# Gated first-layer and multi-head second-layer cross-attention with residual and layer norm

A Trainium2 kernel in raw Bass, and a series of changes to it. Each change is traced through the code, then its result is given.

The kernel handles four batches: `batch(0, False)` is written out, and the rest run in a `Fori` loop on the PE, scalar, vector and Pool engines, while the sync engine moves data. Each batch starts with a `head` that builds the batch's operands and the gated first layer, while finishing tiles 6 and 7 of the batch before. Eight steps follow in which `scores`, `s_bias`, `exp`, `normalise`, `pT`, `pv` and `ln_stats` form a pipeline over 128-row tiles. Matmul operands are split into a high part (scalar engine) and a low part (vector engine) for `three_pass`. The eight PSUM banks are shared by the phases, and cumulative semaphore counts order the handovers.

## The inputs

The reference program's inputs, by name, type and shape:

~~~text
x: float32 [4, 1024, 256]
ctx_1024: float32 [4, 77, 256]
fside_Bx16xSxS2_0: float32 [4, 16, 1024, 77]
L0_xattn_Wq: float32 [256, 256]
L0_xattn_bq: float32 [256]
L0_xattn_Wk: float32 [256, 256]
L0_xattn_bk: float32 [256]
L0_xattn_Wv: float32 [256, 256]
L0_xattn_bv: float32 [256]
L0_xattn_W1: float32 [256, 256]
L0_xattn_b1: float32 [256]
L0_xattn_W2: float32 [256, 256]
L0_xattn_b2: float32 [256]
L0_xattn_W3: float32 [256, 256]
L0_xattn_b3: float32 [256]
L0_xattn_gamma: float32 [1]
L1_xattn_wq: float32 [256, 1024]
L1_xattn_bq: float32 [1024]
L1_xattn_wk: float32 [256, 1024]
L1_xattn_bk: float32 [1024]
L1_xattn_wv: float32 [256, 1024]
L1_xattn_bv: float32 [1024]
L1_xattn_wo: float32 [1024, 256]
L1_xattn_bo: float32 [256]
L1_xattn_ln_g: float32 [256]
L1_xattn_ln_b: float32 [256]
~~~

## The kernel

This version passes the check below. Parts that the changes do not touch are left out, as marked.

~~~python
from contextlib import ExitStack
import concourse.bass as bass
from concourse import mybir
F32 = mybir.dt.float32
F32R = mybir.dt.float32r
ALU = mybir.AluOpType
ACT = mybir.ActivationFunctionType
AX = mybir.AxisListType
P = 128
NB, SEQ, D = 4, 1024, 256
KEYS, HEADS, DK = 77, 16, 64
DC = D // P
TILES = SEQ // P
GROUP = 4
GROUPS = TILES // GROUP
PAIRS = HEADS // 2
HK = HEADS * KEYS
HKP = -(-HK // P) * P
CH = HKP // P
PW = 2 * KEYS
AK = NB * KEYS
BANK = 512
SCORE_PAIRS = [(0, 3), (3, 6), (6, 8)]
SCORE_COLS = [(a * PW, b * PW) for a, b in SCORE_PAIRS]
PT_FILLS = [(0, 4), (4, 8), (8, 10)]
PT_BANK = [0, 1, 0]
HALVES = [(0, HEADS // 2), (HEADS // 2, HEADS)]
SLOTS = 4
YSLOTS = 4
VSTRIDE = P + PW
VWIDTH = P + PAIRS * VSTRIDE
SCALE = DK ** -0.5
EPS = 1e-6
VO_FILLS = CH // 2
VO_IN_STEP = [range(0, 3), range(3, VO_FILLS)]
assert SCALE == 0.125 and CH == PT_FILLS[-1][1]
C_BK0, C_BV0, C_BQ0, C_BQ1, C_BK1, C_BV1 = 0, 2, 4, 6, 14, 22
NCOLS = 30
R_BV0, R_B1, R_B2, R_B3, R_LNG, R_LNB = range(6)
def build(nc, x, xT, cT, fside, wq0, wk0T, wv0T, w1T, w2T, w3T, wqT, wk, wv, wo, cols, rows, bo, gamma, ident_in, out):
    x_v = x.rearrange("(b g i p) d -> p b g i d", b=NB, g=GROUPS, i=GROUP)
# ... lines 42 to 44 left out
    with ExitStack() as ctx:
        def sb(name, shape, dt=F32):
            return ctx.enter_context(nc.sbuf_tensor(name, shape, dt))
        def sem(name):
            return ctx.enter_context(nc.semaphore(name))
# ... lines 50 to 106 left out
        cT_sb = rb1[:, 0:DC * AK].rearrange("p (c n) -> p c n", c=DC)
        bias_rows = blk_k[:, 0:4 * D].rearrange("p (r d) -> p r d", r=4)
        bq0_rep = rb1[:, DC * AK:DC * AK + DC * P].rearrange("p (c n) -> p c n", c=DC)
        ps = [ctx.enter_context(nc.psum_tensor(f"bank{i}", [P, BANK], F32)) for i in range(8)]
        S_BANK, T_BANK, O_BANK, E_BANK, X_BANK = ps[0:3], ps[3:5], ps[5], ps[6], ps[7]
        L0_BANK = [E_BANK, X_BANK]
        X1T_BANK = [O_BANK, T_BANK[1]]
        ld_ctx, ld_w0, ld_wkv, ld_w123, ld_vec, ld_w1 = (sem(f"ld_{n}") for n in ("ctx", "w0", "wkv", "w123", "vec", "w1"))
        f_loaded = [sem(f"f_loaded{i}") for i in range(SLOTS)]
        xT_loaded = sem("xT_loaded")
        x_loaded = [sem(f"x_loaded{g}") for g in range(GROUPS)]
        out_stored = [sem(f"out_stored{i}") for i in range(YSLOTS)]
        consts_set, wsum_ready, su_filled, su_act, su_dve = (sem(n) for n in ("consts_set", "wsum_ready", "su_filled", "su_act", "su_dve"))
        vvs_step, pads_set = sem("vvs_step"), sem("pads_set")
        vvs_chain, pool_chain = sem("vvs_chain"), sem("pool_chain")
        energy_filled, g_filled, rb_filled, attnT_filled = (sem(n) for n in ("energy_filled", "g_filled", "rb_filled", "attnT_filled"))
# ... lines 123 to 126 left out
        blk_v_ready, e_biased, negmax0_ready, rsum0_ready, g_lo_ready = (sem(n) for n in ("blk_v_ready", "e_biased", "negmax0_ready", "rsum0_ready", "g_lo_ready"))
        rb1_ready, aT_lo_ready, gated, x1T_lo_ready, vo_lo_ready = (sem(n) for n in ("rb1_ready", "aT_lo_ready", "gated", "x1T_lo_ready", "vo_lo_ready"))
        s_biased, negmax_ready, rsum_ready, pT_lo_ready = (sem(n) for n in ("s_biased", "negmax_ready", "rsum_ready", "pT_lo_ready"))
        y_summed, y_stats, y_meanvar, var_ready, y_normed = (sem(n) for n in ("y_summed", "y_stats", "y_meanvar", "var_ready", "y_normed"))
        attn_ready, x1_ready, f_biased, probs_ready = (sem(n) for n in ("attn_ready", "x1_ready", "f_biased", "probs_ready"))
        rstd_ready, y_scaled, y_final = (sem(n) for n in ("rstd_ready", "y_scaled", "y_final"))
        def f_slot(s, a=0, b=HK):
            return fs[:, (s % SLOTS) * HKP + a:(s % SLOTS) * HKP + b]
        SETUP = ([("kT0", i, "act") for i in range(DC)] + [("vT0", i, "dve") for i in range(DC)]
                 + [kv for j in range(PAIRS) for kv in (("kh", j, "act"), ("vh", j, "dve"))]
                 + [("m", i, "act") for i in range(DC)] + [("rb0", 0, "dve")] + [("vvs", b, "dve") for b in range(NB)])
        N_SETUP = len(SETUP)
        N_PADS_EARLY, N_PADS = 5, 9
        HEAD_WEIGHTS_USED = 2 * DC + 2 * PAIRS
        def evacuated(i):
            who = SETUP[i][2]
            return (su_act if who == "act" else su_dve), sum(w == who for _, _, w in SETUP[:i + 1])
        block = ctx.enter_context(nc.Block())
        @block.sync
# ... lines 146 to 157 left out
            def batch(b, first, last):
                if not first:
                    store(b - 1, 5)
                    store(b - 1, 6)
                    sp.wait_ge(y_summed, b * TILES)
                    load_x(b, 1)
                    store(b - 1, 7)
                for s in range(TILES):
                    if s >= 2:
                        sp.wait_ge(pT_filled, 3 * (b * TILES + s - 1))
                        if s + 2 < TILES:
                            load_f(b, s + 2)
                        elif not last:
                            load_f(b + 1, s + 2 - TILES)
                    elif s + 2 < TILES:
                        if not first:
                            sp.wait_ge(pT_filled, 3 * (b * TILES + s - 1))
                        load_f(b, s + 2)
                    if s == 0 and not last:
                        sp.wait_ge(energy_filled, GROUPS * (b + 1))
                        load_xT(b + 1)
                    if s >= 3:
                        store(b, s - 3)
                    if s == 6 and not last:
                        sp.wait_ge(y_summed, b * TILES + 4)
                        load_x(b + 1, 0)
# ... lines 184 to 209 left out
        def _(pe):
# ... lines 211 to 215 left out
            def setup():
                pe.wait_ge(ld_ctx, 16)
                pe.wait_ge(ld_w0, 48)
                for i, (what, n, _) in enumerate(SETUP):
                    if i >= 8:
                        pe.wait_ge(*evacuated(i - 8))
                    dst = ps[i % 8]
                    if what == "kh" and n == 0:
                        pe.wait_ge(ld_wkv, 32)
                    if what == "m" and n == 0:
                        pe.wait_ge(*evacuated(DC - 1))
                    if what == "rb0":
                        pe.wait_ge(consts_set, 1)
                    if what == "vvs" and n == 0:
                        pe.wait_ge(*evacuated(2 * DC - 1))
                        pe.wait_ge(wsum_ready, 2)
                    for c in range(DC):
                        first, last = c == 0, c == DC - 1
                        if what == "kT0":
                            ins = mm(dst[:, 0:AK], wk0_sb[:, c, n * P:(n + 1) * P], cT_sb[:, c, :], start=first, stop=last)
                        elif what == "vT0":
                            ins = mm(dst[:, 0:AK], wv0_sb[:, c, n * P:(n + 1) * P], cT_sb[:, c, :], start=first, stop=last)
                        elif what == "kh":
                            ins = mm(dst[:, 0:AK], wk_sb[:, c, n * P:(n + 1) * P], cT_sb[:, c, :], start=first, stop=last)
                        elif what == "vh":
                            ins = mm(dst[:, 0:AK], wv_sb[:, c, n * P:(n + 1) * P], cT_sb[:, c, :], start=first, stop=last)
                        elif what == "m":
                            ins = mm(dst[:, 0:AK], wq0_sb[:, c, n * P:(n + 1) * P], kT0[:, c, :], start=first, stop=last)
                        elif what == "rb0":
                            ins = mm(dst[:, 0:AK], bq0_rep[:, c, :], kT0[:, c, :], start=first, stop=last)
                        elif what == "vvs":
                            ins = mm(dst[0:KEYS, 0:D], cT_sb[:, c, n * KEYS:(n + 1) * KEYS], wv0_sb[:, c, :], start=first, stop=last)
                    if what == "vvs":
                        for c in range(DC):
                            ins = mm(dst[0:KEYS, D:2 * D], vT0[:, c, n * KEYS:(n + 1) * KEYS], wsum[:, c * D:(c + 1) * D],
                                     start=c == 0, stop=c == DC - 1)
                    ins.then_inc(su_filled, 1)
            def energy(b, g, prev):
                if prev:
                    pe.wait_ge(gated, b * TILES - 1 + g)
                for i in range(GROUP):
                    for c in range(DC):
# ... lines 258 to 284 left out
            def l0_out(b, i):
                if i < 2:
                    pe.wait_ge(aT_lo_ready, b * GROUPS + i + 1)
                else:
                    pe.wait_ge(gated, b * TILES + i - 1)
                v = bass.ds(b * BANK, BANK)
                three_pass(L0_BANK[i % 2][:, :], aT_hi[:, i, :], aT_lo[:, i, :], vvs_hi[:, v], vvs_lo[:, v], True, True).then_inc(l0_filled, 1)
            def x1T(b, i, prev):
                pe.wait_ge(x1_ready, b * TILES + i + 1)
                if i >= 2:
                    pe.wait_ge(x1T_lo_ready, b * TILES + i - 1)
                elif prev and i == 0:
                    pe.wait_ge(y_summed, b * TILES)
                elif prev:
                    pe.wait_ge(pT_lo_ready, 3 * b * TILES - 1)
                for c in range(DC):
                    ins = nc.tensor.transpose(X1T_BANK[i % 2][:, c * P:(c + 1) * P], xrow[:, i * D + c * P:i * D + (c + 1) * P], ident[:, :])
                ins.then_inc(x1T_filled, 1)
            def vo_fill(b, n, prev):
                if n == 0:
                    pe.wait_ge(blk_v_ready, b + 1)
                    if prev:
                        pe.wait_ge(pT_lo_ready, 3 * b * TILES)
                elif n == 1:
                    pe.wait_ge(x1T_lo_ready, (b + 1) * TILES)
                else:
                    pe.wait_ge(vo_lo_ready, b * VO_FILLS + n - 1)
                for half in range(2):
                    c = 2 * n + half
                    dst = T_BANK[n % 2][:, half * D:(half + 1) * D]
                    pairs = [pr for pr in range(PAIRS) if pr * PW < (c + 1) * P and (pr + 1) * PW > c * P]
                    for pr in pairs:
                        at = P + pr * VSTRIDE + c * P - pr * PW
                        ins = mm(dst, blk_v[:, at:at + P], wo_sb[:, pr, :], start=pr == pairs[0], stop=c > 0 and pr == pairs[-1])
                    if c == 0:
                        ins = mm(dst, sel_h0[:, :], bo_sb[:, :], start=False, stop=True)
                ins.then_inc(vo_filled, 1)
            def scores(b, s, k, first_tile_of_batch):
                if k == 0:
                    pe.wait_ge(x1T_lo_ready, b * TILES + s + 1)
                if first_tile_of_batch:
                    pe.wait_ge(rb1_ready, 3 * b + k + 1)
                    if k == 0:
                        pe.wait_ge(g_lo_ready, (b + 1) * 6)
                else:
                    pe.wait_ge(s_biased, 3 * (b * TILES + s) - 2 + k)
                a, e = SCORE_COLS[k]
                for c in range(DC):
                    ins = three_pass(S_BANK[k][:, 0:e - a], x1T_hi[:, s, c * P:(c + 1) * P], x1T_lo[:, s, c * P:(c + 1) * P],
                                     g_hi[:, c, a:e], g_lo[:, c, a:e], c == 0, c == DC - 1)
                ins.then_inc(scores_filled, 1)
            def pT(b, s, k):
                at = 3 * (b * TILES + s)
                if k < 2:
                    pe.wait_ge(probs_ready, 2 * (b * TILES + s) + k + 1)
                if k == 2:
                    pe.wait_ge(pT_lo_ready, at + 1)
                elif s == 0 and k == 0:
                    pe.wait_ge(vo_lo_ready, (b + 1) * VO_FILLS)
                elif s > 0:
                    pe.wait_ge(pT_lo_ready, at - (0 if k == 0 else 1))
                c0, c1 = PT_FILLS[k]
                for c in range(c0, c1):
                    ins = nc.tensor.transpose(T_BANK[PT_BANK[k]][:, (c - c0) * P:(c - c0 + 1) * P],
                                              f_slot(s, c * P, (c + 1) * P), ident[:, :])
                ins.then_inc(pT_filled, 1)
            def pv(b, s, k):
                pe.wait_ge(pT_lo_ready, 3 * (b * TILES + s) + k + 1)
                if k == 0 and s == 0:
                    pe.wait_ge(x1T_lo_ready, (b + 1) * TILES)
                elif k == 0:
                    pe.wait_ge(y_summed, b * TILES + s)
                c0, c1 = PT_FILLS[k]
                for c in range(c0, c1):
                    ins = three_pass(O_BANK[:, 0:D], pt_hi[:, c, :], pt_lo[:, c, :], vo_hi[:, c, :], vo_lo[:, c, :], c == 0, c == CH - 1)
                if k == 2:
                    ins.then_inc(out_filled, 1)
            def head(b, prev, cur):
                if cur:
                    pe.wait_ge(xT_loaded, 16 * (b + 1))
                    energy(b, 0, prev)
                    energy(b, 1, prev)
                if prev:
                    pT(b - 1, 6, 0)
                    pT(b - 1, 6, 1)
                if cur:
                    pe.wait_ge(blk_k_ready, b + 1)
                    for n in range(3):
                        g_fill(b, n, prev)
                if prev:
                    pT(b - 1, 6, 2)
                if cur:
                    for n in range(3, 6):
                        g_fill(b, n, prev)
                if prev:
                    for k in range(3):
                        pv(b - 1, 6, k)
                if cur:
                    attnT(b, 0)
                if prev:
                    pT(b - 1, 7, 0)
                    pT(b - 1, 7, 1)
                if cur:
                    rb_fill(b, 0)
                    rb_fill(b, 1)
                if prev:
                    pT(b - 1, 7, 2)
                if cur:
                    rb_fill(b, 2)
                    attnT(b, 1)
                if prev:
                    for k in range(3):
                        pv(b - 1, 7, k)
                if cur:
                    for i in range(TILES):
                        l0_out(b, i)
                        if i:
                            x1T(b, i - 1, prev)
                    x1T(b, TILES - 1, prev)
            def batch(b, prev):
                head(b, prev, True)
                for s in range(TILES):
                    if s < 2:
                        for k in range(3):
                            scores(b, s, k, s == 0)
                        for n in VO_IN_STEP[s]:
                            vo_fill(b, n, prev)
                        continue
                    pT(b, s - 2, 0)
                    scores(b, s, 0, False)
                    pT(b, s - 2, 1)
                    scores(b, s, 1, False)
                    pT(b, s - 2, 2)
                    pv(b, s - 2, 0)
                    scores(b, s, 2, False)
                    pv(b, s - 2, 1)
                    pv(b, s - 2, 2)
            setup()
            for who, i in (("act", 0), ("dve", 0)):
                last = max(n for n in range(N_SETUP) if SETUP[n][2] == who)
                pe.wait_ge(*evacuated(last))
            pe.wait_ge(vvs_step, 3 * NB)
            pe.wait_ge(pads_set, N_PADS)
            pe.wait_ge(ld_w1, 32)
            batch(0, False)
            with pe.Fori(1, NB) as b:
                batch(b, True)
            head(NB, True, False)
        @block.scalar
        def _(act):
            copy = nc.scalar.copy
            act.dma_start(ident[:, :], ident_in).then_inc(ld_vec, 16)
            act.dma_start(cols_sb[:, :], cols).then_inc(ld_vec, 16)
            act.dma_start(small[:, 0:1], gamma.partition_broadcast(P)).then_inc(ld_vec, 16)
            act.dma_start(bias_rows, rows[R_BV0:R_B3 + 1, :].partition_broadcast(P)).then_inc(ld_vec, 16)
            act.dma_start(ln_gb[:, :, :], rows[R_LNG:R_LNB + 1, :].partition_broadcast(P)).then_inc(ld_vec, 16)
            act.dma_start(bo_sb[:, :], bo).then_inc(ld_vec, 16)
            def setup():
                act.wait_ge(ld_vec, 96)
                for c in range(DC):
                    ins = copy(bq0_rep[:, c, :], cols_sb[:, C_BQ0 + c:C_BQ0 + c + 1].broadcast_to([P, P]))
                ins.then_inc(consts_set, 1)
                for pr in range(PAIRS):
                    copy(bq_rep[:, pr, :], cols_sb[:, C_BQ1 + pr:C_BQ1 + pr + 1].broadcast_to([P, P]))
                act.wait_ge(pads_set, N_PADS_EARLY)
                for i, (what, n, who) in enumerate(SETUP):
                    src = ps[i % 8][:, 0:AK]
                    if what == "vvs":
                        act.wait_ge(vvs_step, 3 * n + 1)
                        copy(vvs_hi[0:KEYS, n * BANK:(n + 1) * BANK], vvs_raw[0:KEYS, :]).then_inc(vvs_step, 1)
                        continue
                    if who != "act":
                        continue
                    act.wait_ge(su_filled, i + 1)
                    if what == "kT0":
                        ins = nc.scalar.activation(kT0[:, n, :], src, ACT.Identity, bias=cols_sb[:, C_BK0 + n:C_BK0 + n + 1])
                    elif what == "kh":
                        if n == 0:
                            act.wait_ge(wsum_ready, 1)
                        ins = nc.scalar.activation(kh_all[:, n, :], src, ACT.Identity, bias=bk8[:, n:n + 1], scale=SCALE)
                    else:
                        ins = copy(m_all[:, n, 0:AK], src)
                    ins.then_inc(su_act, 1)
            def blk_k_copy(b, prev):
                if prev:
                    act.wait_ge(rb_filled, 3 * b)
                view = blk_k[:, :].rearrange("p (r n) -> p r n", r=PAIRS)
                copy(view[0:DK, :, 0:KEYS], kh_all[0:DK, :, bass.ds(b * KEYS, KEYS)])
                copy(view[DK:P, :, KEYS:PW], kh_all[DK:P, :, bass.ds(b * KEYS, KEYS)]).then_inc(blk_k_ready, 1)
            def g_split(b, n):
                c, k = n // 3, n % 3
                a, e = SCORE_COLS[k]
                act.wait_ge(g_filled, b * 6 + n + 1)
                copy(g_hi[:, c, a:e], S_BANK[k][:, 0:e - a]).then_inc(g_hi_ready, 1)
            def vo_split(b, n):
                act.wait_ge(vo_filled, b * VO_FILLS + n + 1)
                copy(vo_hi[:, 2 * n:2 * n + 2, :].rearrange("p c n -> p (c n)"), T_BANK[n % 2][:, :]).then_inc(vo_hi_ready, 1)
            def exp0(b, g):
                act.wait_ge(negmax0_ready, b * GROUPS + g + 1)
                for i in range(g * GROUP, (g + 1) * GROUP):
                    e = attn[:, i * P:i * P + KEYS]
                    ins = nc.scalar.activation(e, e, ACT.Exp, bias=negmax0[:, i:i + 1], accum_out=sums0[:, i:i + 1])
                ins.then_inc(exp0_done, 1)
            def aT_split(b, g):
                act.wait_ge(attnT_filled, b * GROUPS + g + 1)
                copy(aT_hi[:, g * GROUP:(g + 1) * GROUP, :].rearrange("p i n -> p (i n)"), L0_BANK[g][:, :]).then_inc(aT_hi_ready, 1)
            def tanh(b, i):
                act.wait_ge(l0_filled, b * TILES + i + 1)
                nc.scalar.activation(th[:, i % 2, :], L0_BANK[i % 2][:, D:2 * D], ACT.Tanh, scale=0.5).then_inc(tanh_ready, 1)
            def x1T_split(b, i):
                act.wait_ge(x1T_filled, b * TILES + i + 1)
                copy(x1T_hi[:, i, :], X1T_BANK[i % 2][:, 0:D]).then_inc(x1T_hi_ready, 1)
            def pT_split(b, s, k):
                c0, c1 = PT_FILLS[k]
                act.wait_ge(pT_filled, 3 * (b * TILES + s) + k + 1)
                copy(pt_hi[:, c0:c1, :].rearrange("p c n -> p (c n)"), T_BANK[PT_BANK[k]][:, 0:(c1 - c0) * P]).then_inc(pT_hi_ready, 1)
            def exp(b, s, h0, h1):
                if h0 == 0:
                    act.wait_ge(negmax_ready, b * TILES + s + 1)
                for h in range(h0, h1):
                    e = f_slot(s, h * KEYS, (h + 1) * KEYS)
                    ins = nc.scalar.activation(e, e, ACT.Exp, bias=negmax[:, s % 2, h:h + 1], accum_out=sums[:, s % 2, h:h + 1])
                    if h + 1 in (HALVES[0][1], HALVES[1][1]):
                        ins.then_inc(exp_done, 1)
            def head(b, prev, cur):
                if cur:
                    blk_k_copy(b, prev)
                if prev:
                    pT_split(b - 1, 6, 0)
                    pT_split(b - 1, 6, 1)
                    exp(b - 1, 7, 0, 2)
                if cur:
                    for n in range(3):
                        g_split(b, n)
                if prev:
                    pT_split(b - 1, 6, 2)
                if cur:
                    exp0(b, 0)
                    for n in range(3, 6):
                        g_split(b, n)
                if prev:
                    exp(b - 1, 7, 2, 16)
                if cur:
                    exp0(b, 1)
                    aT_split(b, 0)
                if prev:
                    for k in range(3):
                        pT_split(b - 1, 7, k)
                if cur:
                    aT_split(b, 1)
                    for i in range(TILES):
                        tanh(b, i)
                        if i:
                            x1T_split(b, i - 1)
                    x1T_split(b, TILES - 1)
            def batch(b, prev):
                head(b, prev, True)
                for s in range(TILES):
                    if s == 0:
                        for n in VO_IN_STEP[0]:
                            vo_split(b, n)
                        continue
                    if s == 1:
                        exp(b, 0, 0, HALVES[0][1])
                        for n in VO_IN_STEP[1]:
                            vo_split(b, n)
                        exp(b, 0, HALVES[1][0], HEADS)
                        continue
                    pT_split(b, s - 2, 0)
                    exp(b, s - 1, 0, 2)
                    pT_split(b, s - 2, 1)
                    exp(b, s - 1, 2, 5)
                    pT_split(b, s - 2, 2)
                    exp(b, s - 1, 5, HEADS)
            setup()
            act.wait_ge(su_dve, 2 * DC // 2 + PAIRS)
            act.wait_ge(pads_set, N_PADS)
            batch(0, False)
            with act.Fori(1, NB) as b:
                batch(b, True)
            head(NB, True, False)
        @block.vector
        def _(dve):
            v = nc.vector
            def setup():
                dve.wait_ge(ld_vec, 96)
                v.tensor_scalar(bk8[:, :], cols_sb[:, C_BK1:C_BK1 + PAIRS], SCALE, None, ALU.mult).then_inc(wsum_ready, 1)
                v.tensor_scalar(small[:, 0:1], small[:, 0:1], 0.5, None, ALU.mult).then_inc(vvs_chain, 1)
                v.tensor_tensor(bias_rows[:, 1, :], bias_rows[:, 1, :], bias_rows[:, 2, :], ALU.add).then_inc(vvs_chain, 1)
                dve.wait_ge(vvs_chain, 2)
                v.tensor_tensor(bias_rows[:, 1, :], bias_rows[:, 1, :], bias_rows[:, 3, :], ALU.add).then_inc(vvs_chain, 1)
                v.tensor_scalar(bias_rows[:, 0, :], bias_rows[:, 0, :], small[:, 0:1], None, ALU.mult).then_inc(vvs_chain, 1)
                dve.wait_ge(ld_w123, 48)
                v.tensor_tensor(wsum, w123[:, 0, :], w123[:, 1, :], ALU.add).then_inc(vvs_chain, 1)
                dve.wait_ge(vvs_chain, 5)
                dve.wait_ge(pads_set, N_PADS_EARLY)
                v.tensor_tensor(wsum, wsum, w123[:, 2, :], ALU.add).then_inc(wsum_ready, 1)
                for i, (what, n, who) in enumerate(SETUP):
                    if who != "dve":
                        continue
                    src = ps[i % 8][:, 0:AK]
                    dve.wait_ge(su_filled, i + 1)
                    if what == "vT0":
                        ins = v.tensor_scalar(vT0[:, n, :], src, cols_sb[:, C_BV0 + n:C_BV0 + n + 1], None, ALU.add)
                    elif what == "vh":
                        ins = v.tensor_scalar(vh_all[:, n, :], src, cols_sb[:, C_BV1 + n:C_BV1 + n + 1], None, ALU.add)
                    elif what == "rb0":
                        ins = v.tensor_copy(rb0[:, :], src)
                    else:
                        if n:
                            dve.wait_ge(vvs_step, 3 * n)
                        v.scalar_tensor_tensor(out=vvs_raw[0:KEYS, 0:D], in0=ps[i % 8][0:KEYS, 0:D], scalar=small[0:KEYS, 0:1],
                                               in1=bias_rows[0:KEYS, 0, :], op0=ALU.mult, op1=ALU.add).then_inc(su_dve, 1)
                        v.tensor_tensor(vvs_raw[0:KEYS, D:2 * D], ps[i % 8][0:KEYS, D:2 * D], bias_rows[0:KEYS, 1, :],
                                        ALU.add).then_inc(vvs_step, 1)
                        dve.wait_ge(vvs_step, 3 * n + 2)
                        v.tensor_tensor(vvs_lo[0:KEYS, n * BANK:(n + 1) * BANK], vvs_raw[0:KEYS, :],
                                        vvs_hi[0:KEYS, n * BANK:(n + 1) * BANK], ALU.subtract).then_inc(vvs_step, 1)
                        continue
                    ins.then_inc(su_dve, 1)
            def blk_v_copy(b, prev):
                if prev:
                    dve.wait_ge(vo_filled, b * VO_FILLS)
                view = blk_v[:, P:].rearrange("p (r n) -> p r n", r=PAIRS)
                v.tensor_copy(view[0:DK, :, 0:KEYS], vh_all[0:DK, :, bass.ds(b * KEYS, KEYS)])
                v.tensor_copy(view[DK:P, :, KEYS:PW], vh_all[DK:P, :, bass.ds(b * KEYS, KEYS)]).then_inc(blk_v_ready, 1)
            def energy(b, g):
# ... lines 612 to 616 left out
                v.tensor_reduce(negmax0[:, g * GROUP:(g + 1) * GROUP], e, AX.X, ALU.max, negate=True).then_inc(negmax0_ready, 1)
            def rsum0_of(b, g):
                dve.wait_ge(exp0_done, b * GROUPS + g + 1)
                v.reciprocal(rsum0[:, g * GROUP:(g + 1) * GROUP], sums0[:, g * GROUP:(g + 1) * GROUP]).then_inc(rsum0_ready, 1)
            def g_split(b, n):
                c, k = n // 3, n % 3
                a, e = SCORE_COLS[k]
                dve.wait_ge(g_hi_ready, b * 6 + n + 1)
                v.tensor_tensor(g_lo[:, c, a:e], S_BANK[k][:, 0:e - a], g_hi[:, c, a:e], ALU.subtract).then_inc(g_lo_ready, 1)
            def rb_copy(b, k, prev):
                a, e = SCORE_COLS[k]
                if k == 0 and prev:
                    dve.wait_ge(f_biased, b * TILES)
                dve.wait_ge(rb_filled, 3 * b + k + 1)
                v.tensor_scalar(rb1[:, a:e], S_BANK[k][:, 0:e - a], 0.5, None, ALU.mult).then_inc(rb1_ready, 1)
            def aT_split(b, g):
                dve.wait_ge(aT_hi_ready, b * GROUPS + g + 1)
                sl = slice(g * GROUP, (g + 1) * GROUP)
                v.tensor_tensor(aT_lo[:, sl, :].rearrange("p i n -> p (i n)"), L0_BANK[g][:, :],
                                aT_hi[:, sl, :].rearrange("p i n -> p (i n)"), ALU.subtract).then_inc(aT_lo_ready, 1)
            def gate(b, i, prev):
                dve.wait_ge(tanh_ready, b * TILES + i + 1)
                if i >= 2 or prev:
                    dve.wait_ge(x1_ready, b * TILES + i - 1)
                v.scalar_tensor_tensor(out=o_sb[:, i % 2, :], in0=th[:, i % 2, :], scalar=1.0, in1=L0_BANK[i % 2][:, 0:D],
                                       op0=ALU.add, op1=ALU.mult).then_inc(gated, 1)
            def x1T_split(b, i):
                dve.wait_ge(x1T_hi_ready, b * TILES + i + 1)
                v.tensor_tensor(x1T_lo[:, i, :], X1T_BANK[i % 2][:, 0:D], x1T_hi[:, i, :], ALU.subtract).then_inc(x1T_lo_ready, 1)
            def vo_split(b, n):
                dve.wait_ge(vo_hi_ready, b * VO_FILLS + n + 1)
                v.tensor_tensor(vo_lo[:, 2 * n:2 * n + 2, :].rearrange("p c n -> p (c n)"), T_BANK[n % 2][:, :],
                                vo_hi[:, 2 * n:2 * n + 2, :].rearrange("p c n -> p (c n)"), ALU.subtract).then_inc(vo_lo_ready, 1)
            def s_bias(b, s, k):
                a, e = SCORE_COLS[k]
                if k == 0:
                    dve.wait_ge(f_biased, b * TILES + s + 1)
                dve.wait_ge(scores_filled, 3 * (b * TILES + s) + k + 1)
                v.scalar_tensor_tensor(out=f_slot(s, a, e), in0=f_slot(s, a, e), scalar=2.0, in1=S_BANK[k][:, 0:e - a],
                                       op0=ALU.mult, op1=ALU.add).then_inc(s_biased, 1)
            def s_max(b, s):
                dve.wait_ge(s_biased, 3 * (b * TILES + s + 1))
                v.tensor_reduce(negmax[:, s % 2, :], f_slot(s).rearrange("p (h n) -> p h n", h=HEADS), AX.X, ALU.max,
                                negate=True).then_inc(negmax_ready, 1)
            def recip(b, s, half):
                h0, h1 = HALVES[half]
                dve.wait_ge(exp_done, 2 * (b * TILES + s) + half + 1)
                v.reciprocal(rsum[:, s % 2, h0:h1], sums[:, s % 2, h0:h1]).then_inc(rsum_ready, 1)
            def pT_split(b, s, k):
                c0, c1 = PT_FILLS[k]
                dve.wait_ge(pT_hi_ready, 3 * (b * TILES + s) + k + 1)
                v.tensor_tensor(pt_lo[:, c0:c1, :].rearrange("p c n -> p (c n)"), T_BANK[PT_BANK[k]][:, 0:(c1 - c0) * P],
                                pt_hi[:, c0:c1, :].rearrange("p c n -> p (c n)"), ALU.subtract).then_inc(pT_lo_ready, 1)
            def ln_stats(b, s, may_be_first):
                t = b * TILES + s
                if not (may_be_first and s < YSLOTS):
                    dve.wait_ge(out_stored[s % YSLOTS], 16 * (TILES // YSLOTS) * b + 16 * (s // YSLOTS))
                dve.wait_ge(out_filled, t + 1)
                yt = y[:, s % YSLOTS, :]
                v.tensor_tensor(yt, O_BANK[:, 0:D], xrow[:, s * D:(s + 1) * D], ALU.add).then_inc(y_summed, 1)
                dve.wait_ge(y_summed, t + 1)
                v.bn_stats(stats[:, :], yt).then_inc(y_stats, 1)
                dve.wait_ge(ld_vec, 96)
                dve.wait_ge(y_stats, t + 1)
                v.bn_aggr(meanvar[:, s % YSLOTS, :], stats[:, :]).then_inc(y_meanvar, 1)
                dve.wait_ge(y_meanvar, t + 1)
                v.tensor_scalar(var_eps[:, s % YSLOTS:s % YSLOTS + 1], meanvar[:, s % YSLOTS, 1:2], EPS, None, ALU.add).then_inc(var_ready, 1)
            def ln_norm(b, s):
                yt = y[:, s % YSLOTS, :]
                dve.wait_ge(rstd_ready, b * TILES + s + 1)
                v.tensor_scalar(yt, yt, meanvar[:, s % YSLOTS, 0:1], rstd[:, s % YSLOTS:s % YSLOTS + 1],
                                ALU.subtract, ALU.mult).then_inc(y_normed, 1)
            def head(b, prev, cur):
                if cur:
# ... lines 691 to 693 left out
                if prev:
                    pT_split(b - 1, 6, 0)
                    pT_split(b - 1, 6, 1)
                    ln_norm(b - 1, 5)
                if cur:
                    for n in range(3):
                        g_split(b, n)
                if prev:
                    pT_split(b - 1, 6, 2)
                if cur:
                    rsum0_of(b, 0)
                    for n in range(3, 6):
                        g_split(b, n)
                if prev:
                    recip(b - 1, 7, 0)
                    ln_stats(b - 1, 6, False)
                    recip(b - 1, 7, 1)
                if cur:
                    rsum0_of(b, 1)
                    aT_split(b, 0)
                if prev:
                    ln_norm(b - 1, 6)
                    pT_split(b - 1, 7, 0)
                    pT_split(b - 1, 7, 1)
                if cur:
                    rb_copy(b, 0, prev)
                    rb_copy(b, 1, prev)
                if prev:
                    pT_split(b - 1, 7, 2)
                if cur:
                    rb_copy(b, 2, prev)
                    aT_split(b, 1)
                if prev:
                    ln_stats(b - 1, 7, False)
                if cur:
                    for i in range(TILES):
                        gate(b, i, prev)
                        if i:
                            x1T_split(b, i - 1)
                        if i == 1 and prev:
                            ln_norm(b - 1, 7)
                    x1T_split(b, TILES - 1)
                elif prev:
                    ln_norm(b - 1, 7)
            def batch(b, prev):
                head(b, prev, True)
                for s in range(TILES):
                    if s < 2:
                        for k in range(3):
                            s_bias(b, s, k)
                        s_max(b, s)
                        if s:
                            recip(b, 0, 0)
                        for n in VO_IN_STEP[s]:
                            vo_split(b, n)
                        if s:
                            recip(b, 0, 1)
                        continue
                    pT_split(b, s - 2, 0)
                    s_bias(b, s, 0)
                    pT_split(b, s - 2, 1)
                    if s > 2:
                        ln_norm(b, s - 3)
                    s_bias(b, s, 1)
                    pT_split(b, s - 2, 2)
                    recip(b, s - 1, 0)
                    s_bias(b, s, 2)
                    s_max(b, s)
                    recip(b, s - 1, 1)
                    ln_stats(b, s - 2, not prev)
            setup()
            dve.wait_ge(su_filled, N_SETUP)
            dve.wait_ge(su_act, evacuated(HEAD_WEIGHTS_USED + DC - 1)[1])
            dve.wait_ge(pads_set, N_PADS)
            batch(0, False)
            with dve.Fori(1, NB) as b:
                batch(b, True)
            head(NB, True, False)
        @block.gpsimd
        def _(pool):
            g_ = nc.gpsimd
            def f_bias(b, s):
                pool.wait_ge(f_loaded[s % SLOTS], 16 * ((TILES // SLOTS) * b + s // SLOTS + 1))
                if s == 0:
                    pool.wait_ge(rb1_ready, 3 * (b + 1))
                g_.tensor_tensor(f_slot(s), f_slot(s), rb1[:, :], ALU.add).then_inc(f_biased, 1)
            def normalise(b, s, half):
                h0, h1 = HALVES[half]
                pool.wait_ge(rsum_ready, 2 * (b * TILES + s) + half + 1)
                p = f_slot(s, h0 * KEYS, h1 * KEYS).rearrange("p (h n) -> p h n", n=KEYS)
                g_.tensor_tensor(p, p, rsum[:, s % 2, h0:h1].unsqueeze(2).broadcast_to([P, h1 - h0, KEYS]), ALU.mult).then_inc(probs_ready, 1)
# ... lines 785 to 789 left out
            def x1(b, i):
                if i % GROUP == 0:
                    pool.wait_ge(x_loaded[i // GROUP], 16 * (b + 1))
                pool.wait_ge(gated, b * TILES + i + 1)
                xt = xrow[:, i * D:(i + 1) * D]
                g_.tensor_tensor(xt, xt, o_sb[:, i % 2, :], ALU.add).then_inc(x1_ready, 1)
            def rstd_of(b, s):
                pool.wait_ge(var_ready, b * TILES + s + 1)
# ... lines 798 to 803 left out
                pool.wait_ge(y_scaled, b * TILES + s + 1)
                g_.tensor_tensor(yt, yt, ln_gb[:, 1, :], ALU.add).then_inc(y_final, 1)
            def head(b, prev, cur):
                if prev:
                    rstd_of(b - 1, 5)
                    ln_affine(b - 1, 5)
                if cur:
                    normalise0(b, 0)
                if prev:
                    normalise(b - 1, 7, 0)
                    rstd_of(b - 1, 6)
                    normalise(b - 1, 7, 1)
                if cur:
                    normalise0(b, 1)
                if prev:
                    ln_affine(b - 1, 6)
                    rstd_of(b - 1, 7)
                if cur:
                    for i in range(TILES):
                        x1(b, i)
                        if i == 1 and prev:
                            ln_affine(b - 1, 7)
                        if i == 3:
                            f_bias(b, 0)
                else:
                    ln_affine(b - 1, 7)
            def batch(b, prev):
                head(b, prev, True)
                for s in range(TILES):
                    if s > 2:
                        rstd_of(b, s - 3)
                    if s + 1 < TILES:
                        f_bias(b, s + 1)
                    if s > 2:
                        ln_affine(b, s - 3)
                    if s:
                        normalise(b, s - 1, 0)
                        normalise(b, s - 1, 1)
            g_.memset(small[:, 1:2], -0.5).then_inc(pads_set, 1)
            g_.memset(sel_h0[:, :], 0.0).then_inc(pool_chain, 1)
            pool.wait_ge(pool_chain, 1)
            g_.memset(sel_h0[:, 0:KEYS], 1.0).then_inc(pads_set, 1)
            g_.memset(vvs_hi[:, :].bitcast(F32), 0.0).then_inc(pads_set, 1)
            g_.memset(vvs_lo[:, :].bitcast(F32), 0.0).then_inc(pads_set, 1)
            g_.memset(m_all[:, :, AK:], 0.0).then_inc(pads_set, 1)
            pool.wait_ge(su_filled, HEAD_WEIGHTS_USED)
            g_.memset(fs[:, :].rearrange("p (s n) -> p s n", s=SLOTS)[:, :, HK:], 0.0).then_inc(pads_set, 1)
            pool.wait_ge(su_filled, N_SETUP)
            pool.wait_ge(vvs_step, 3 * NB)
            g_.memset(attn[:, :].rearrange("p (i n) -> p i n", i=TILES)[:, :, KEYS:], 0.0).then_inc(pads_set, 1)
            g_.memset(blk_k[:, :], 0.0).then_inc(pads_set, 1)
            g_.memset(blk_v[:, :], 0.0).then_inc(pads_set, 1)
            batch(0, False)
            with pool.Fori(1, NB) as b:
                batch(b, True)
            head(NB, True, False)
_OUT = (NB, SEQ, D)
def kernel(**inputs):
# ... lines 862 to 881 left out
    args = [nc.dram_tensor(k, v.shape, mybir.dt.from_np(v.dtype), kind="ExternalInput").ap() for k, v in arrays.items()]
    args.append(nc.dram_tensor("out_0", (NB * SEQ, D), F32, kind="ExternalOutput").ap())
# ... lines 884 to 887 left out
~~~

## The check

Each version is built for the chip and then run in the instruction-level simulator with its race detector on. The run must end, and the outputs must be finite and agree with the reference within bounds. A version can fail by a data race (a PSUM bank conflict among them), a semaphore race, a deadlock, NaN or inf, wrong values, a read of memory that it has not written, or a refusal by the build. The simulator fills memory that was never written with NaN and refuses most reads of bytes that still belong to an earlier tile.

## Change 1, to the kernel above

~~~diff
--- before.py
+++ after.py
@@ -32,6 +32,7 @@
 SCALE = DK ** -0.5
 EPS = 1e-6
 VO_FILLS = CH // 2
+X1T_LAG = 2
 VO_IN_STEP = [range(0, 3), range(3, VO_FILLS)]
 assert SCALE == 0.125 and CH == PT_FILLS[-1][1]
 C_BK0, C_BV0, C_BQ0, C_BQ1, C_BK1, C_BV1 = 0, 2, 4, 6, 14, 22
@@ -110,7 +111,9 @@
         ps = [ctx.enter_context(nc.psum_tensor(f"bank{i}", [P, BANK], F32)) for i in range(8)]
         S_BANK, T_BANK, O_BANK, E_BANK, X_BANK = ps[0:3], ps[3:5], ps[5], ps[6], ps[7]
         L0_BANK = [E_BANK, X_BANK]
-        X1T_BANK = [O_BANK, T_BANK[1]]
+        GATE_BANK = [E_BANK, X_BANK, S_BANK[1], S_BANK[2]]
+        X1T_BANK = [O_BANK, T_BANK[1], S_BANK[0]]
+        NG, NX = len(GATE_BANK), len(X1T_BANK)
         ld_ctx, ld_w0, ld_wkv, ld_w123, ld_vec, ld_w1 = (sem(f"ld_{n}") for n in ("ctx", "w0", "wkv", "w123", "vec", "w1"))
         f_loaded = [sem(f"f_loaded{i}") for i in range(SLOTS)]
         xT_loaded = sem("xT_loaded")
@@ -407,14 +410,15 @@
                     if s < 2:
                         for k in range(3):
                             scores(b, s, k, s == 0)
-                        for n in VO_IN_STEP[s]:
-                            vo_fill(b, n, prev)
+                            n = 3 * s + k
+                            if n < VO_FILLS:
+                                vo_fill(b, n, prev)
                         continue
                     pT(b, s - 2, 0)
+                    pT(b, s - 2, 1)
                     scores(b, s, 0, False)
-                    pT(b, s - 2, 1)
+                    pT(b, s - 2, 2)
                     scores(b, s, 1, False)
-                    pT(b, s - 2, 2)
                     pv(b, s - 2, 0)
                     scores(b, s, 2, False)
                     pv(b, s - 2, 1)
@@ -510,33 +514,34 @@
                 if cur:
                     blk_k_copy(b, prev)
                 if prev:
+                    exp(b - 1, 7, 0, 7)
                     pT_split(b - 1, 6, 0)
                     pT_split(b - 1, 6, 1)
-                    exp(b - 1, 7, 0, 2)
                 if cur:
                     for n in range(3):
                         g_split(b, n)
                 if prev:
                     pT_split(b - 1, 6, 2)
-                if cur:
-                    exp0(b, 0)
+                    exp(b - 1, 7, 7, 10)
+                if cur:
                     for n in range(3, 6):
                         g_split(b, n)
-                if prev:
-                    exp(b - 1, 7, 2, 16)
-                if cur:
+                    exp0(b, 0)
+                if prev:
+                    exp(b - 1, 7, 10, 16)
+                if cur:
+                    aT_split(b, 0)
                     exp0(b, 1)
-                    aT_split(b, 0)
                 if prev:
                     for k in range(3):
                         pT_split(b - 1, 7, k)
                 if cur:
                     aT_split(b, 1)
-                    for i in range(TILES):
-                        tanh(b, i)
-                        if i:
-                            x1T_split(b, i - 1)
-                    x1T_split(b, TILES - 1)
+                    for i in range(TILES + X1T_LAG):
+                        if i < TILES:
+                            tanh(b, i)
+                        if i >= X1T_LAG:
+                            x1T_split(b, i - X1T_LAG)
             def batch(b, prev):
                 head(b, prev, True)
                 for s in range(TILES):
@@ -638,11 +643,11 @@
                 dve.wait_ge(tanh_ready, b * TILES + i + 1)
                 if i >= 2 or prev:
                     dve.wait_ge(x1_ready, b * TILES + i - 1)
-                v.scalar_tensor_tensor(out=o_sb[:, i % 2, :], in0=th[:, i % 2, :], scalar=1.0, in1=L0_BANK[i % 2][:, 0:D],
+                v.scalar_tensor_tensor(out=o_sb[:, i % 2, :], in0=th[:, i % 2, :], scalar=1.0, in1=GATE_BANK[i % NG][:, 0:D],
                                        op0=ALU.add, op1=ALU.mult).then_inc(gated, 1)
             def x1T_split(b, i):
                 dve.wait_ge(x1T_hi_ready, b * TILES + i + 1)
-                v.tensor_tensor(x1T_lo[:, i, :], X1T_BANK[i % 2][:, 0:D], x1T_hi[:, i, :], ALU.subtract).then_inc(x1T_lo_ready, 1)
+                v.tensor_tensor(x1T_lo[:, i, :], X1T_BANK[i % NX][:, 0:D], x1T_hi[:, i, :], ALU.subtract).then_inc(x1T_lo_ready, 1)
             def vo_split(b, n):
                 dve.wait_ge(vo_hi_ready, b * VO_FILLS + n + 1)
                 v.tensor_tensor(vo_lo[:, 2 * n:2 * n + 2, :].rearrange("p c n -> p (c n)"), T_BANK[n % 2][:, :],
@@ -700,17 +705,17 @@
                         g_split(b, n)
                 if prev:
                     pT_split(b - 1, 6, 2)
-                if cur:
-                    rsum0_of(b, 0)
+                    recip(b - 1, 7, 0)
+                if cur:
                     for n in range(3, 6):
                         g_split(b, n)
-                if prev:
-                    recip(b - 1, 7, 0)
+                    rsum0_of(b, 0)
+                if prev:
                     ln_stats(b - 1, 6, False)
                     recip(b - 1, 7, 1)
                 if cur:
+                    aT_split(b, 0)
                     rsum0_of(b, 1)
-                    aT_split(b, 0)
                 if prev:
                     ln_norm(b - 1, 6)
                     pT_split(b - 1, 7, 0)
@@ -741,21 +746,20 @@
                     if s < 2:
                         for k in range(3):
                             s_bias(b, s, k)
+                            if 3 * s + k < VO_FILLS:
+                                vo_split(b, 3 * s + k)
                         s_max(b, s)
                         if s:
-                            recip(b, 0, 0)
-                        for n in VO_IN_STEP[s]:
-                            vo_split(b, n)
-                        if s:
-                            recip(b, 0, 1)
+                            recip(b, s - 1, 0)
+                            recip(b, s - 1, 1)
                         continue
                     pT_split(b, s - 2, 0)
+                    pT_split(b, s - 2, 1)
                     s_bias(b, s, 0)
-                    pT_split(b, s - 2, 1)
+                    pT_split(b, s - 2, 2)
                     if s > 2:
                         ln_norm(b, s - 3)
                     s_bias(b, s, 1)
-                    pT_split(b, s - 2, 2)
                     recip(b, s - 1, 0)
                     s_bias(b, s, 2)
                     s_max(b, s)
~~~

The change defines GATE_BANK and a three-entry X1T_BANK, indexes the vector engine's gate and x1T_split by them, lags the scalar engine's x1T_split by two tiles, and reorders vo_fill, pT, exp and recip calls. Two things are to be checked: whether gate and x1T_split on the vector engine read the banks that l0_out and x1T fill, and whether the scalar engine's X1T_LAG order leaves every wait reachable.

`l0_out` writes `L0_BANK[i % 2]`, so tile 2 lands in E_BANK, while `gate` reads `GATE_BANK[i % NG][:, 0:D]`, which with NG = 4 is S_BANK[1]. That gate uses an older fill. This fault only makes values wrong, and values are compared after the run.

`x1T` still writes `X1T_BANK[i % 2]`; the vector engine's `x1T_split` reads `X1T_BANK[i % NX]` with NX = 3. Split 3 therefore reads O_BANK, and x1T 4 writes O_BANK. x1T 4 waits for `x1T_lo_ready` of 3, given by split 2, and for `x1_ready` of 5, which leads back to gate 4. On the vector engine gate 4 stands before split 3. No wait covers split 3, so the PE write and the vector read of one bank are unordered; the Trainium skill's PSUM page counts that as a collision.

The lagged scalar order is reachable. tanh i needs `l0_out` i, which stands behind x1T i-2 and so gate i-2; that gate needs tanh i-2 and, through vector split i-4, scalar split i-4, both already passed. The race in O_BANK remains.

Verdict: it fails with a data race.

Result: the version failed with a data race.

~~~text
PsumBankConflict: PSUM bank conflict (core 0): PE WRITE(bank5) and the earlier DVE READ(bank5) both use PSUM bank 5, partitions 0-31, and nothing orders them: the earlier instruction is DVE instruction #58 and engine PE is only synchronized with DVE instructions through #57. Two engines may not access one 2048-byte PSUM bank within the same 32-partition quadrant at the same time, reads included and whether or not their bytes overlap (here partitions 0-127 on DVE and 0-127 on PE): the bank is one single-ported RAM per partition and the hardware does not arbitrate. On trn2 the NEFF runs to completion and NRT reports TRAINIUM_NC_ERROR_TYPE_PSUM_COLLISION (NRT_EXEC_COMPLETED_WITH_ERR, code 1004), a colliding read can return corrupted data and a colliding Activation or DVE write is mostly dropped; measured for every pairing of a PE write, an Activation read or write and a DVE read or write in one block, clean across quadrants and across banks. Order the two with a semaphore wait, or put them on different banks. (neuron-cc's scheduler fences such pairs, in a pass concourse does not run; Tile serializes the accesses to each PSUM bank.)
[cut]
~~~

## Change 2, to the kernel above

~~~diff
--- before.py
+++ after.py
@@ -32,7 +32,6 @@
 SCALE = DK ** -0.5
 EPS = 1e-6
 VO_FILLS = CH // 2
-VO_IN_STEP = [range(0, 3), range(3, VO_FILLS)]
 assert SCALE == 0.125 and CH == PT_FILLS[-1][1]
 C_BK0, C_BV0, C_BQ0, C_BQ1, C_BK1, C_BV1 = 0, 2, 4, 6, 14, 22
 NCOLS = 30
@@ -407,14 +406,15 @@
                     if s < 2:
                         for k in range(3):
                             scores(b, s, k, s == 0)
-                        for n in VO_IN_STEP[s]:
-                            vo_fill(b, n, prev)
+                            n = 3 * s + k
+                            if n < VO_FILLS:
+                                vo_fill(b, n, prev)
                         continue
                     pT(b, s - 2, 0)
+                    pT(b, s - 2, 1)
                     scores(b, s, 0, False)
-                    pT(b, s - 2, 1)
+                    pT(b, s - 2, 2)
                     scores(b, s, 1, False)
-                    pT(b, s - 2, 2)
                     pv(b, s - 2, 0)
                     scores(b, s, 2, False)
                     pv(b, s - 2, 1)
@@ -540,22 +540,18 @@
             def batch(b, prev):
                 head(b, prev, True)
                 for s in range(TILES):
-                    if s == 0:
-                        for n in VO_IN_STEP[0]:
-                            vo_split(b, n)
-                        continue
-                    if s == 1:
-                        exp(b, 0, 0, HALVES[0][1])
-                        for n in VO_IN_STEP[1]:
-                            vo_split(b, n)
-                        exp(b, 0, HALVES[1][0], HEADS)
+                    if s < 2:
+                        for k in range(3):
+                            if 3 * s + k < VO_FILLS:
+                                vo_split(b, 3 * s + k)
+                        if s:
+                            exp(b, s - 1, 0, HEADS)
                         continue
                     pT_split(b, s - 2, 0)
-                    exp(b, s - 1, 0, 2)
                     pT_split(b, s - 2, 1)
-                    exp(b, s - 1, 2, 5)
+                    exp(b, s - 1, 0, 4)
                     pT_split(b, s - 2, 2)
-                    exp(b, s - 1, 5, HEADS)
+                    exp(b, s - 1, 4, HEADS)
             setup()
             act.wait_ge(su_dve, 2 * DC // 2 + PAIRS)
             act.wait_ge(pads_set, N_PADS)
@@ -741,17 +737,17 @@
                     if s < 2:
                         for k in range(3):
                             s_bias(b, s, k)
+                            if 3 * s + k < VO_FILLS:
+                                vo_split(b, 3 * s + k)
                         s_max(b, s)
                         if s:
-                            recip(b, 0, 0)
-                        for n in VO_IN_STEP[s]:
-                            vo_split(b, n)
-                        if s:
-                            recip(b, 0, 1)
+                            recip(b, s - 1, 0)
+                            recip(b, s - 1, 1)
                         continue
                     pT_split(b, s - 2, 0)
+                    pT_split(b, s - 2, 1)
                     s_bias(b, s, 0)
-                    pT_split(b, s - 2, 1)
+                    pT_split(b, s - 2, 2)
                     if s > 2:
                         ln_norm(b, s - 3)
                     s_bias(b, s, 1)
@@ -807,10 +803,10 @@
                 if prev:
                     rstd_of(b - 1, 5)
                     ln_affine(b - 1, 5)
+                    normalise(b - 1, 7, 0)
                 if cur:
                     normalise0(b, 0)
                 if prev:
-                    normalise(b - 1, 7, 0)
                     rstd_of(b - 1, 6)
                     normalise(b - 1, 7, 1)
                 if cur:
~~~

The change interleaves vo_fill and vo_split with the first two tiles' scores, issues pT fills earlier, regroups exp, and moves normalise(b - 1, 7, 0) ahead of normalise0(b, 0). Two things are to be checked: whether normalise(b - 1, 7, 0) can get its rsum_ready count before normalise0(b, 0) runs, and whether the vector engine's batch splits each pT fill once, so that pT_lo_ready rises by three per tile.

`normalise(b - 1, 7, 0)` waits for the `rsum_ready` that `recip(b - 1, 7, 0)` raises. That recip waits for an `exp_done` raised inside `exp(b - 1, 7, 2, 16)` on the scalar engine, and the one Pool count printed on the vector path, `rstd_ready` for `ln_norm(b - 1, 5)`, comes from `rstd_of(b - 1, 5)`, still earlier on Pool. The moved call also needs `prev`, so `batch(0, False)` never runs it.

The diff adds `pT_split(b, s - 2, 2)` after `s_bias(b, s, 0)`, but the old call after `s_bias(b, s, 1)` stays. Each step from s = 2 on makes four splits. Both copies write `pt_lo[:, 8:10, :]` and wait for the same `pT_hi_ready`, 3 for tile 0, so the second wait is already met. At s = 2 only `s_bias(b, 2, 1)` lies between. Its `scores_filled` leads to `pT(b, 0, 2)`, which waited for `pT_lo_ready` of 1, the split of fill 0. No wait between the copies covers the first copy's increment, so the two writes are unordered.

The pair stores equal values, but the surplus count harms a chip too: at s = 3, `pT(b, 1, 2)` finds its 4 before tile 1 is split.

Verdict: it fails with a data race.

Result: the version failed with a data race.

~~~text
RaceCondition: Single-core race (core 0)
WRITE(pt_lo) without proper synchronization with prior op WRITE(pt_lo) which is DVE instruction #84, but this WRITE is only synchronized with DVE instructions through #81.
Prior Instruction I-2986 : DVE TensorTensor wait:S[pT_hi_ready]>=3 out=[dt.float32r@pt_lo_set+1024:[[1280, 128], [1, 256]]] in=[dt.float32@bank3_set:[[512, 128], [1, 256]], dt.float32r@pt_hi_set+1024:[[1280, 128], [1, 256]]] op=AluOpType.subtract  update:S[pT_lo_ready]++1
Current Instruction I-2990 : DVE TensorTensor wait:S[pT_hi_ready]>=3 out=[dt.float32r@pt_lo_set+1024:[[1280, 128], [1, 256]]] in=[dt.float32@bank3_set:[[512, 128], [1, 256]], dt.float32r@pt_hi_set+1024:[[1280, 128], [1, 256]]] op=AluOpType.subtract  update:S[pT_lo_ready]++1
~~~

## Change 3, to the kernel above

~~~diff
--- before.py
+++ after.py
@@ -32,6 +32,7 @@
 SCALE = DK ** -0.5
 EPS = 1e-6
 VO_FILLS = CH // 2
+X1T_LAG = 2
 VO_IN_STEP = [range(0, 3), range(3, VO_FILLS)]
 assert SCALE == 0.125 and CH == PT_FILLS[-1][1]
 C_BK0, C_BV0, C_BQ0, C_BQ1, C_BK1, C_BV1 = 0, 2, 4, 6, 14, 22
@@ -110,7 +111,9 @@
         ps = [ctx.enter_context(nc.psum_tensor(f"bank{i}", [P, BANK], F32)) for i in range(8)]
         S_BANK, T_BANK, O_BANK, E_BANK, X_BANK = ps[0:3], ps[3:5], ps[5], ps[6], ps[7]
         L0_BANK = [E_BANK, X_BANK]
-        X1T_BANK = [O_BANK, T_BANK[1]]
+        GATE_BANK = [E_BANK, X_BANK, S_BANK[1], S_BANK[2]]
+        X1T_BANK = [O_BANK, T_BANK[1], S_BANK[0]]
+        NG, NX = len(GATE_BANK), len(X1T_BANK)
         ld_ctx, ld_w0, ld_wkv, ld_w123, ld_vec, ld_w1 = (sem(f"ld_{n}") for n in ("ctx", "w0", "wkv", "w123", "vec", "w1"))
         f_loaded = [sem(f"f_loaded{i}") for i in range(SLOTS)]
         xT_loaded = sem("xT_loaded")
@@ -298,7 +301,7 @@
                 elif prev:
                     pe.wait_ge(pT_lo_ready, 3 * b * TILES - 1)
                 for c in range(DC):
-                    ins = nc.tensor.transpose(X1T_BANK[i % 2][:, c * P:(c + 1) * P], xrow[:, i * D + c * P:i * D + (c + 1) * P], ident[:, :])
+                    ins = nc.tensor.transpose(X1T_BANK[i % NX][:, c * P:(c + 1) * P], xrow[:, i * D + c * P:i * D + (c + 1) * P], ident[:, :])
                 ins.then_inc(x1T_filled, 1)
             def vo_fill(b, n, prev):
                 if n == 0:
@@ -323,9 +326,11 @@
                 if k == 0:
                     pe.wait_ge(x1T_lo_ready, b * TILES + s + 1)
                 if first_tile_of_batch:
-                    pe.wait_ge(rb1_ready, 3 * b + k + 1)
                     if k == 0:
                         pe.wait_ge(g_lo_ready, (b + 1) * 6)
+                        pe.wait_ge(x1T_lo_ready, (b + 1) * TILES)
+                    else:
+                        pe.wait_ge(gated, (b + 1) * TILES)
                 else:
                     pe.wait_ge(s_biased, 3 * (b * TILES + s) - 2 + k)
                 a, e = SCORE_COLS[k]
@@ -642,7 +647,7 @@
                                        op0=ALU.add, op1=ALU.mult).then_inc(gated, 1)
             def x1T_split(b, i):
                 dve.wait_ge(x1T_hi_ready, b * TILES + i + 1)
-                v.tensor_tensor(x1T_lo[:, i, :], X1T_BANK[i % 2][:, 0:D], x1T_hi[:, i, :], ALU.subtract).then_inc(x1T_lo_ready, 1)
+                v.tensor_tensor(x1T_lo[:, i, :], X1T_BANK[i % NX][:, 0:D], x1T_hi[:, i, :], ALU.subtract).then_inc(x1T_lo_ready, 1)
             def vo_split(b, n):
                 dve.wait_ge(vo_hi_ready, b * VO_FILLS + n + 1)
                 v.tensor_tensor(vo_lo[:, 2 * n:2 * n + 2, :].rearrange("p c n -> p (c n)"), T_BANK[n % 2][:, :],
@@ -700,17 +705,17 @@
                         g_split(b, n)
                 if prev:
                     pT_split(b - 1, 6, 2)
-                if cur:
-                    rsum0_of(b, 0)
+                    recip(b - 1, 7, 0)
+                if cur:
                     for n in range(3, 6):
                         g_split(b, n)
-                if prev:
-                    recip(b - 1, 7, 0)
+                    rsum0_of(b, 0)
+                if prev:
                     ln_stats(b - 1, 6, False)
                     recip(b - 1, 7, 1)
                 if cur:
+                    aT_split(b, 0)
                     rsum0_of(b, 1)
-                    aT_split(b, 0)
                 if prev:
                     ln_norm(b - 1, 6)
                     pT_split(b - 1, 7, 0)
@@ -726,13 +731,13 @@
                 if prev:
                     ln_stats(b - 1, 7, False)
                 if cur:
-                    for i in range(TILES):
-                        gate(b, i, prev)
-                        if i:
-                            x1T_split(b, i - 1)
+                    for i in range(TILES + X1T_LAG):
+                        if i < TILES:
+                            gate(b, i, prev)
+                        if i >= X1T_LAG:
+                            x1T_split(b, i - X1T_LAG)
                         if i == 1 and prev:
                             ln_norm(b - 1, 7)
-                    x1T_split(b, TILES - 1)
                 elif prev:
                     ln_norm(b - 1, 7)
             def batch(b, prev):
~~~

The change gives X1T_BANK a third bank, S_BANK[0], lags the vector engine's x1T_split by two tiles, replaces the rb1_ready waits in scores, and reorders recip, rsum0_of and aT_split. Two things are to be checked: whether x1T and both x1T_split functions use the same bank for each tile, and whether the new x1T_lo_ready and gated waits keep scores behind every earlier read of S_BANK.

`x1T` and the vector engine's `x1T_split` index `X1T_BANK[i % NX]` with NX = 3, so tiles 0 to 3 use O_BANK, T_BANK[1], S_BANK[0], O_BANK. The scalar engine's `x1T_split` is not in the diff and copies from `X1T_BANK[i % 2][:, 0:D]`. For tile 2 it reads O_BANK instead of S_BANK[0], which also gives x1T_hi the wrong tile.

x1T 3 writes O_BANK. It waits for `x1T_lo_ready` of 2, given by vector split 1, and for `x1_ready` of 4, which leads back through gate 3 to tanh 3. On the scalar engine tanh 3 stands before split 2. Neither wait covers scalar split 2, so its read and the PE write of O_BANK are unordered: a race, met before any value is compared.

The scores waits hold. `x1T_lo_ready` of (b+1)*8 and `gated` of (b+1)*8 count every split and gate. The `rb_copy` reads are covered because x1T 7 waits for `x1_ready` of 8, issued on Pool after `f_bias(b, 0)` waited for `rb1_ready` of 3*(b+1).

Verdict: it fails with a data race.

Result: the version failed with a data race.

~~~text
PsumBankConflict: PSUM bank conflict (core 0): PE WRITE(bank5) and the earlier Activation READ(bank5) both use PSUM bank 5, partitions 0-31, and nothing orders them: the earlier instruction is Activation instruction #57 and engine PE is only synchronized with Activation instructions through #56. Two engines may not access one 2048-byte PSUM bank within the same 32-partition quadrant at the same time, reads included and whether or not their bytes overlap (here partitions 0-127 on Activation and 0-127 on PE): the bank is one single-ported RAM per partition and the hardware does not arbitrate. On trn2 the NEFF runs to completion and NRT reports TRAINIUM_NC_ERROR_TYPE_PSUM_COLLISION (NRT_EXEC_COMPLETED_WITH_ERR, code 1004), a colliding read can return corrupted data and a colliding Activation or DVE write is mostly dropped; measured for every pairing of a PE write, an Activation read or write and a DVE read or write in one block, clean across quadrants and across banks. Order the two with a semaphore wait, or put them on different banks. (neuron-cc's scheduler fences such pairs, in a pass concourse does not run; Tile serializes the accesses to each PSUM bank.)
[cut]
~~~

## Change 4, to the kernel above

~~~diff
--- before.py
+++ after.py
@@ -32,7 +32,6 @@
 SCALE = DK ** -0.5
 EPS = 1e-6
 VO_FILLS = CH // 2
-VO_IN_STEP = [range(0, 3), range(3, VO_FILLS)]
 assert SCALE == 0.125 and CH == PT_FILLS[-1][1]
 C_BK0, C_BV0, C_BQ0, C_BQ1, C_BK1, C_BV1 = 0, 2, 4, 6, 14, 22
 NCOLS = 30
@@ -407,14 +406,15 @@
                     if s < 2:
                         for k in range(3):
                             scores(b, s, k, s == 0)
-                        for n in VO_IN_STEP[s]:
-                            vo_fill(b, n, prev)
+                            n = 3 * s + k
+                            if n < VO_FILLS:
+                                vo_fill(b, n, prev)
                         continue
                     pT(b, s - 2, 0)
+                    pT(b, s - 2, 1)
                     scores(b, s, 0, False)
-                    pT(b, s - 2, 1)
+                    pT(b, s - 2, 2)
                     scores(b, s, 1, False)
-                    pT(b, s - 2, 2)
                     pv(b, s - 2, 0)
                     scores(b, s, 2, False)
                     pv(b, s - 2, 1)
@@ -540,22 +540,18 @@
             def batch(b, prev):
                 head(b, prev, True)
                 for s in range(TILES):
-                    if s == 0:
-                        for n in VO_IN_STEP[0]:
-                            vo_split(b, n)
-                        continue
-                    if s == 1:
-                        exp(b, 0, 0, HALVES[0][1])
-                        for n in VO_IN_STEP[1]:
-                            vo_split(b, n)
-                        exp(b, 0, HALVES[1][0], HEADS)
+                    if s < 2:
+                        for k in range(3):
+                            if 3 * s + k < VO_FILLS:
+                                vo_split(b, 3 * s + k)
+                        if s:
+                            exp(b, s - 1, 0, HEADS)
                         continue
                     pT_split(b, s - 2, 0)
-                    exp(b, s - 1, 0, 2)
                     pT_split(b, s - 2, 1)
-                    exp(b, s - 1, 2, 5)
+                    exp(b, s - 1, 0, 4)
                     pT_split(b, s - 2, 2)
-                    exp(b, s - 1, 5, HEADS)
+                    exp(b, s - 1, 4, HEADS)
             setup()
             act.wait_ge(su_dve, 2 * DC // 2 + PAIRS)
             act.wait_ge(pads_set, N_PADS)
@@ -577,7 +573,6 @@
                 dve.wait_ge(ld_w123, 48)
                 v.tensor_tensor(wsum, w123[:, 0, :], w123[:, 1, :], ALU.add).then_inc(vvs_chain, 1)
                 dve.wait_ge(vvs_chain, 5)
-                dve.wait_ge(pads_set, N_PADS_EARLY)
                 v.tensor_tensor(wsum, wsum, w123[:, 2, :], ALU.add).then_inc(wsum_ready, 1)
                 for i, (what, n, who) in enumerate(SETUP):
                     if who != "dve":
@@ -676,7 +671,6 @@
                 v.tensor_tensor(yt, O_BANK[:, 0:D], xrow[:, s * D:(s + 1) * D], ALU.add).then_inc(y_summed, 1)
                 dve.wait_ge(y_summed, t + 1)
                 v.bn_stats(stats[:, :], yt).then_inc(y_stats, 1)
-                dve.wait_ge(ld_vec, 96)
                 dve.wait_ge(y_stats, t + 1)
                 v.bn_aggr(meanvar[:, s % YSLOTS, :], stats[:, :]).then_inc(y_meanvar, 1)
                 dve.wait_ge(y_meanvar, t + 1)
@@ -741,21 +735,20 @@
                     if s < 2:
                         for k in range(3):
                             s_bias(b, s, k)
+                            if 3 * s + k < VO_FILLS:
+                                vo_split(b, 3 * s + k)
                         s_max(b, s)
                         if s:
-                            recip(b, 0, 0)
-                        for n in VO_IN_STEP[s]:
-                            vo_split(b, n)
-                        if s:
-                            recip(b, 0, 1)
+                            recip(b, s - 1, 0)
+                            recip(b, s - 1, 1)
                         continue
                     pT_split(b, s - 2, 0)
+                    pT_split(b, s - 2, 1)
                     s_bias(b, s, 0)
-                    pT_split(b, s - 2, 1)
+                    pT_split(b, s - 2, 2)
                     if s > 2:
                         ln_norm(b, s - 3)
                     s_bias(b, s, 1)
-                    pT_split(b, s - 2, 2)
                     recip(b, s - 1, 0)
                     s_bias(b, s, 2)
                     s_max(b, s)
~~~

The change interleaves vo_fill and vo_split with scores, issues pT fills earlier, regroups exp, and removes the vector engine's pads_set wait in setup and ld_vec wait in ln_stats. Two things are to be checked: whether the vvs_lo writes stay ordered after the memset of vvs_lo, and whether the new orders of pT, scores, pT_split and s_bias leave every wait reachable across engines.

Pool's first five `pads_set` increments cover small, sel_h0, vvs_hi, vvs_lo and m_all. The scalar engine keeps `act.wait_ge(pads_set, N_PADS_EARLY)` before its vvs_hi copies, each of which raises `vvs_step` to 3n+2. The vector engine writes vvs_lo only after `dve.wait_ge(vvs_step, 3 * n + 2)`, so the memset stays ahead. `ld_vec` was awaited at 96 in setup and no printed line lowers it; `bn_aggr` reads stats, ordered by `y_stats`.

In steps 0 and 1, `vo_fill` n follows scores n and vector `vo_split` n follows s_bias n, for n = 0 to 4. The scalar engine splits all five before `exp(b, 0, ...)`, whose `negmax_ready` comes from step 0.

From step 2 the PE runs pT 0, pT 1, scores 0, pT 2, scores 1. The vector engine runs splits 0 and 1, s_bias 0, split 2, s_bias 1; the scalar engine runs splits 0 and 1, four heads, split 2. pT 2 needs `pT_lo_ready` of at+1, given by split 0; scores need s_bias of the tile before; exp needs step s-1's s_max. Every producer stands earlier, and the old third split is removed, so counts rise by three.

Verdict: it passes the check.

Result: the version passed the check.
